# A change to a kernel

A Trainium2 kernel in raw Bass. Each change is traced through the code before it is run; then its result is given, and at the end why.

## The inputs

From the reference program:

~~~python
kernel_name = 'mk_cond_resid_d4_seqx_r2_b9a6c9'
~~~

The reference program's inputs, by name, type and shape:

~~~text
x: float32 [128, 128, 2048]
cond_128: float32 [128, 128]
fside_S_0: float32 [128]
L0_cond_weight: float32 [128, 32, 9]
L0_cond_c_weight: float32 [128, 128]
L1_cond_W0: float32 [128, 128]
L1_cond_b0: float32 [128]
L1_cond_W1: float32 [128, 128]
L1_cond_b1: float32 [128]
L1_cond_W2: float32 [128, 8]
L1_cond_b2: float32 [8]
L1_cond_weight: float32 [8, 128, 128, 1]
L1_cond_bias_k: float32 [8, 128]
L2_cond_W0: float32 [128, 128]
L2_cond_b0: float32 [128]
L2_cond_W1: float32 [128, 128]
L2_cond_b1: float32 [128]
L2_cond_W2: float32 [128, 8]
L2_cond_b2: float32 [8]
L2_cond_weight: float32 [8, 128, 128, 1]
L2_cond_bias_k: float32 [8, 128]
L3_cond_weight: float32 [128, 32, 9]
L3_cond_c_weight: float32 [128, 128]
~~~

## The kernel

This version passes the check below. Lines that stand in the diff are not repeated here, as marked.

~~~python
import concourse.bass as bass
from concourse import mybir
from contextlib import ExitStack
def cond_resid_kernel(nc: bass.Bass, a, out):
    f32, f32r = mybir.dt.float32, mybir.dt.float32r
    ALU, ACT, AX = mybir.AluOpType, mybir.ActivationFunctionType, mybir.AxisListType
    B, C, L = a["x"].shape
    GROUP = a["W0"].shape[0]
    TAPS = a["W0"].shape[1] // C
# ... lines 10 to 53 stand in the diff
        m_pair = sb("m_pair", [C, 2, C], f32r)
        m_saved = nc.dram_tensor("m_saved", [ODD, C, 2, C], f32).ap()
# ... lines 56 to 72 stand in the diff
        total = [sb(f"total{l}", [B, 1]) for l in range(2)]
# ... lines 74 to 94 stand in the diff
        small_loaded = sem("small_operands_loaded")
# ... lines 96 to 108 stand in the diff
        h2_ready = sem("hidden2_in_sbuf")
        score_done = sem("scores_in_psum")
        top_ready = sem("score_maximum_negated")
        exp_ready = sem("exponentials_ready")
        share_ready = sem("one_over_their_sum")
        att_ready = sem("attention_ready")
        diag_ready = sem("attention_on_diagonal")
        att_t_done = sem("attention_transposed_in_psum")
        att_t_ready = sem("attention_transposed_in_sbuf")
        mix_done = sem("mix_half_in_psum")
        mix_copied = sem("mix_half_in_sbuf")
        bias_l_done = sem("layer_bias_in_psum")
# ... lines 121 to 144 stand in the diff
        m_done = sem("middle_matrix_in_psum")
        m_ready = sem("middle_matrix_in_sbuf")
# ... lines 147 to 166 stand in the diff
        def halves(tile, half):
            return tile[:, half * PH // 2:(half + 1) * PH // 2, :]
        block = ctx.enter_context(nc.Block())
# ... lines 170 to 182 stand in the diff
            def spread_m(b, slot):
                sp.wait_ge(m_stored, DMA * (b + 1))
                for q in range(PH):
# ... lines 186 to 303 stand in the diff
                act.dma_start(expert[l][:, :, :], a[f"e{l}"].rearrange("k r c -> r k c")
                              ).then_inc(experts_loaded, DMA)
            act.wait_ge(small_loaded, DMA)
            for l in range(2):
# ... lines 308 to 314 stand in the diff
                                     ).then_inc(h2_ready, 1)
            for l in range(2):
                act.wait_ge(top_ready, l + 1)
                nc.scalar.activation(att[l][:, :], early[2 + l][0:B, 0:K], ACT.Exp, bias=top[l][:, :],
                                     accum_out=total[l][:, :]).then_inc(exp_ready, 1)
            for l in range(2):
                for n in range(2):
                    act.wait_ge(mix_done, 2 * l + n + 1)
                    nc.scalar.copy(mix[l][:, :, :].rearrange("p b k -> p (b k)")[:, n * N:(n + 1) * N],
                                   early[2 + n]).then_inc(mix_copied, 1)
            act.wait_ge(bias_l_done, 2)
# ... lines 326 to 385 stand in the diff
                        if k == 0:
                            wait(dve, m_done, b)
                        else:
                            dve.wait_ge(mix_ready[l], K * b + k)
                        nc.vector.scalar_tensor_tensor(mixed[l][:, :], expert[l][:, k, :],
                                                       mix[l][:, b, k:k + 1],
                                                       ident[:, :] if k == 0 else mixed[l][:, :],
# ... lines 393 to 453 stand in the diff
                for h in range(2):
                    ks = slice(h * K // 2, (h + 1) * K // 2)
                    nc.vector.tensor_tensor(vec_part[:, :, ks], mix[l][:, :, ks],
# ... lines 457 to 463 stand in the diff
                nc.vector.tensor_tensor(to[:, :], to[:, :], bias_l[:, l, :], ALU.add
                                        ).then_inc(vec_summed, 1)
# ... lines 466 to 549 stand in the diff
                for g in range(G):
                    for part, x in ((0, x1_hi), (0, x1_lo), (1, x1_hi)):
                        for q in range(PH):
                            mm = nc.tensor.matmul(tile[:, q, :], m_rows[rows_of(q), slot, g, part, :],
# ... lines 554 to 567 stand in the diff
                nc.tensor.matmul(early[l][:, 0:B], w0[l][:, :], cond_t[:, :], start=True, stop=True
                                 ).then_inc(h1_done, 1)
            for l in range(2):
                nc.tensor.matmul(early[2 + l][:, 0:B], cw[l][:, :], cond_t[:, :], start=True, stop=True
                                 ).then_inc(ctx_done, 1)
            for l in range(2):
                pe.wait_ge(h1_ready, l + 1)
                nc.tensor.matmul(early[l][:, 0:B], w1[l][:, :], h1[l][:, :], start=True, stop=True
                                 ).then_inc(h2_done, 1)
            pe.wait_ge(ident_ready, 1)
            pe.wait_ge(rows_loaded, 2 * DMA)
            pe.wait_ge(ctx_ready, 2)
            for l in range(2):
                pe.wait_ge(h2_ready, l + 1)
# ... lines 582 to 593 stand in the diff
                                    ).then_inc(att_t_done, 1)
            pe.wait_ge(exp_ready, 2)
            for l in range(2):
                pe.wait_ge(diag_ready, l + 1)
# ... lines 598 to 606 stand in the diff
                                 start=True, stop=True).then_inc(bias_l_done, 1)
            def expert_vectors(l):
                w, vector = ((expert_t, bias1), (expert[1], carried))[l]
                for k in range(K):
                    mm = nc.tensor.matmul(vec_ps[:, k // (K // 2), k % (K // 2) * B:][:, 0:B],
                                          w[:, k, :], vector[:, :], start=True, stop=True)
                mm.then_inc(vec_done, 1)
            pe.wait_ge(bias4_all, 1)
            pe.wait_ge(bias_l_ready, 1)
            pe.wait_ge(expert_t_loaded, DMA)
            expert_vectors(0)
            pe.wait_ge(mix_copied, 4)
            middle_matrix(0, banks[1])
            middle(0, 0, banks[0])
# ... lines 621 to 646 stand in the diff
    from concourse.bass_utils import run_bass_kernel_spmd
    def grouped(w):
        out_c, in_c, k = w.shape
        return w.reshape(out_c // in_c, in_c, in_c, k).transpose(2, 3, 0, 1).reshape(in_c, -1)
    v = {n: np.asarray(x) for n, x in inputs.items()}
    laid = {
        "x": v["x"],
        "W0": grouped(v["L0_cond_weight"]), "W1": grouped(v["L3_cond_weight"]),
        "e0": v["L1_cond_weight"][..., 0], "e1": v["L2_cond_weight"][..., 0].transpose(0, 2, 1),
        "e0_t": v["L1_cond_weight"][..., 0].transpose(0, 2, 1),
    }
    middle = [f"L{l + 1}_cond_" for l in range(2)]
    laid["small"] = np.concatenate(
        [v["cond_128"].T, v["fside_S_0"][:, None], *(v[n + "W0"] for n in middle),
         *(v[n + "W1"] for n in middle), v["L0_cond_c_weight"].T, v["L3_cond_c_weight"].T,
         *(v[n + "W2"] for n in middle), *(v[n + "b0"][:, None] for n in middle),
         *(v[n + "b1"][:, None] for n in middle)], axis=1)
    laid["b2"] = np.stack([v[n + "b2"] for n in middle])[None]
    laid["bias_k"] = np.stack([v[n + "bias_k"] for n in middle], axis=1)
    nc = bacc.Bacc("TRN2", target_bir_lowering=False, num_devices=1)
    arrays, args = {}, {}
    for name, x in laid.items():
        x = np.ascontiguousarray(x)
        arrays[f"in_{name}"] = x
        args[name] = nc.dram_tensor(f"in_{name}", x.shape, mybir.dt.from_np(x.dtype),
                                    kind="ExternalInput").ap()
    out = nc.dram_tensor("out", v["x"].shape, mybir.dt.from_np(v["x"].dtype),
                         kind="ExternalOutput").ap()
    cond_resid_kernel(nc, args, out)
    return run_bass_kernel_spmd(nc, [arrays], core_ids=[0]).results[0]["out"]
~~~

## The check

Each version is built for the chip and then run in the instruction-level simulator with its race detector on. The run must end, and the outputs must be finite and agree with the reference within bounds. A version can fail by a data race, a semaphore race, a deadlock, NaN or inf, wrong values, a read of memory that it has not written, or a refusal by the build. The simulator fills memory that was never written with NaN and refuses most reads of bytes that still belong to an earlier tile. The race detector takes semaphore waits and drains, with what follows from them, as order. Queue order serves between TensorE's matmuls and transposes, except in the row-tile case below; on another engine it does not order a compute instruction's write after an earlier compute instruction's read, whatever the distance. It also counts as data races, when nothing orders them, two engines on one PSUM bank and 32-partition quadrant, reads included; two matmuls from different row tiles of one tiling mode into one bank and quadrant; and two Pool instructions in which different Q7 cores both read or both write the same 16 partitions, the cores being counted from each operand's start partition. A wait on an engine's compute instruction covers its earlier compute instructions. Most reads of SBUF or PSUM bytes last written under another tensor's name are refused, padding included.

## Change 1, to the kernel above

~~~diff
--- before.py
+++ after.py
@@ -10,44 +10,26 @@
     G = C // GROUP
     PH = C // GROUP
     N = L // PH
-    BLK = (PH + TAPS - 1) // PH
-    HALO = BLK // 2
-    STRIPS = PH * BLK
+    EDGE = TAPS // 2
     K = a["e0"].shape[0]
     DMA = 16
     ODD = 2
-    out_rows = out.rearrange("b (g c) l -> b c g l", g=G)
-    def of_group(g):
-        return slice(g, G * (GROUP - 1) + g + 1, G)
     def rows_of(n):
         return slice(GROUP * n, GROUP * (n + 1))
-    def by_channel(columns):
-        return columns.rearrange("p (g c) -> p c g", g=G)
     ctx = ExitStack()
     with ctx:
         def sb(name, shape, dt=f32):
             return ctx.enter_context(nc.sbuf_tensor(name, shape, dt))
         def sem(name):
             return ctx.enter_context(nc.semaphore(name))
-        x_in = sb("x_in", [C, ODD, L])
-        x_hi = sb("x_hi", [C, PH // 2, N + 2 * HALO, 2], f32r)
-        x_lo = sb("x_lo", [C, PH // 2, N + 2 * HALO, 2], f32r)
+        x_in = sb("x_in", [C, ODD, L + 2 * EDGE])
         x1_hi = sb("x1_hi", [C, G, N], f32r)
         x1_lo = sb("x1_lo", [C, G, N], f32r)
-        x3_ch = sb("x3_ch", [C, PH, N])
-        x3_ph = sb("x3_ph", [C, G, N])
-        x3_hi = sb("x3_hi", [C, G, N + 2 * HALO], f32r)
-        x3_lo = sb("x3_lo", [C, G, N + 2 * HALO], f32r)
-        x4_ph = sb("x4_ph", [C, G, N])
-        x4_ch = sb("x4_ch", [C, PH, N])
-        x_out = sb("x_out", [C, ODD, L])
-        taps0 = sb("taps0", [C, TAPS, GROUP])
-        w0_hi = sb("w0_hi", [C, STRIPS, PH, GROUP], f32r)
-        w0_lo = sb("w0_lo", [C, STRIPS, PH, GROUP], f32r)
-        band = x_out[:, 1, 0:STRIPS * C].rearrange("r (j g o) -> r j g o", j=STRIPS, g=G)
-        w1_hi = sb("w1_hi", [C, BLK, G, C], f32r)
-        w1_lo = sb("w1_lo", [C, BLK, G, C], f32r)
+        x3 = sb("x3", [C, L + 2 * EDGE])
+        x4 = sb("x4", [C, ODD, G, N])
+        taps = [sb(f"taps{l}", [C, TAPS, G, GROUP]) for l in range(2)]
         expert = [sb(f"expert{l}", [C, K, C]) for l in range(2)]
+        expert_t = sb("expert_t", [C, K, C])
         mix = [sb(f"mix{l}", [C, B, K]) for l in range(2)]
         mixed = [sb(f"mixed{l}", [C, C]) for l in range(2)]
         m_t = sb("m_t", [C, C])
@@ -56,17 +38,18 @@
         m_rows = sb("m_rows", [C, ODD, G, 2, C], f32r)
         bias1 = sb("bias1", [C, B])
         bias_l = sb("bias_l", [C, 2, B])
-        bias4 = sb("bias4", [C, B])
         bias4_ch = sb("bias4_ch", [C, B])
+        bias4_g = sb("bias4_g", [C, G, B])
+        bias4 = sb("bias4", [C, G, B])
         bias3 = sb("bias3", [C, B])
-        bias3_ch = sb("bias3_ch", [C, B])
         carried = sb("carried", [C, B])
-        bias3_now = sb("bias3_now", [C, 1])
-        bias4_now = sb("bias4_now", [C, 1])
+        bias3_now = sb("bias3_now", [C, ODD])
+        bias4_now = sb("bias4_now", [C, ODD, G])
         ident = sb("ident", [C, C])
         ones = sb("ones", [C, C])
-        turn = sb("turn", [C, C])
         in_rank = sb("in_rank", [C, GROUP])
+        in_group = sb("in_group", [C, G])
+        spread = sb("spread", [C, PH, GROUP])
         b2 = sb("b2", [1, 2, K])
         bias_k = sb("bias_k", [K, 2, C])
         top = [sb(f"top{l}", [B, 1]) for l in range(2)]
@@ -74,21 +57,16 @@
         share = [sb(f"share{l}", [B, 1]) for l in range(2)]
         att = [sb(f"att{l}", [B, K]) for l in range(2)]
         att_t = sb("att_t", [K, 2, B])
-        att_diag = [t[0:B, :, :].rearrange("p g n -> p (g n)")[:, 0:B * K] for t in (x4_ph, x4_ch)]
-        expert_t = x3_ph[:, :, :].rearrange("p g n -> p (g n)")[:, 0:K * C].rearrange(
-            "p (k c) -> p k c", k=K)
-        vec_part = x3_ch[:, :, :].rearrange("p q n -> p (q n)")[:, 0:B * K].rearrange(
-            "p (b k) -> p b k", k=K)
-        spare = x3_ph[:, G // 2:, :].rearrange("p g n -> p (g n)")
-        small = spare[:, 0:a["small"].shape[1]]
+        att_diag = [sb(f"att_diag{l}", [B, B, K]) for l in range(2)]
+        vec_part = sb("vec_part", [C, B, K])
+        small = sb("small", list(a["small"].shape))
         columns = iter(range(small.shape[1]))
         def take(width):
             first = [next(columns) for _ in range(width)][0]
             return small[:, first:first + width]
         cond_t, side = take(B), take(1)
         w0, w1, cw, w2, b0, b1 = ([take(width) for l in range(2)] for width in (C, C, C, K, 1, 1))
-        spare = x3_ch[:, PH // 2:, :].rearrange("p q n -> p (q n)")
-        h1, h2 = ([spare[:, (2 * n + l) * B:(2 * n + l + 1) * B] for l in range(2)] for n in range(2))
+        h1, h2 = ([sb(f"h{n}_{l}", [C, B]) for l in range(2)] for n in (1, 2))
         banks = [ctx.enter_context(nc.psum_tensor(f"banks{n}", [C, PH, N], f32)) for n in range(2)]
         early = [banks[1][:, n, :] for n in range(PH)]
         vec_ps = banks[1][:, 0:2, 0:K // 2 * B]
@@ -96,13 +74,11 @@
         rows_loaded = sem("b2_and_bias_k_loaded")
         experts_loaded = sem("experts_loaded")
         expert_t_loaded = sem("transposed_experts_loaded")
-        taps0_loaded = sem("conv1_taps_loaded")
-        taps1_placed = sem("conv4_taps_placed")
-        zeroed = sem("ident_ones_halos_filled")
-        strips_zeroed = sem("conv1_weights_zeroed")
+        taps_loaded = [sem(f"taps{l}_loaded") for l in range(2)]
+        zeroed = sem("ident_ones_edges_filled")
         ident_ready = sem("identity_ready")
-        rank_ready = sem("row_in_group_mask_ready")
-        turn_ready = sem("channel_order_matrix_ready")
+        masks_ready = sem("rank_group_and_spread_masks_ready")
+        taps_ready = sem("taps_with_residual")
         h1_done = sem("hidden1_in_psum")
         h1_ready = sem("hidden1_in_sbuf")
         h2_done = sem("hidden2_in_psum")
@@ -121,24 +97,14 @@
         bias_l_ready = sem("layer_bias_in_sbuf")
         ctx_done = sem("context_in_psum")
         ctx_ready = sem("context_bias_in_sbuf")
-        bias4_done = sem("bias4_by_row_in_psum")
-        bias4_all = sem("bias4_by_row_in_sbuf")
+        bias4_g_ready = sem("bias4_by_group_ready")
+        bias4_done = sem("bias4_by_segment_row_in_psum")
+        bias4_all = sem("bias4_by_segment_row_in_sbuf")
         vec_done = sem("expert_vectors_in_psum")
         vec_weighted = sem("expert_vectors_weighted")
         vec_summed = sem("expert_vectors_summed")
-        bias3_done = sem("x3_bias_by_row_in_psum")
-        bias3_all = sem("x3_bias_by_row_in_sbuf")
-        taps0_ready = sem("conv1_taps_with_residual")
-        w0_hi_ready = sem("conv1_weights_high")
-        w0_lo_ready = sem("conv1_weights_low")
-        band_zeroed = sem("band_zeroed")
-        band_ready = sem("band_with_residual")
-        w1_hi_ready = sem("conv4_weights_high")
-        w1_lo_ready = sem("conv4_weights_low")
         x_loaded = [sem(f"x_loaded{n}") for n in range(ODD)]
-        x_hi_ready = sem("x_high_ready")
-        x_lo_ready = sem("x_low_ready")
-        conv1_done = sem("conv1_group_done")
+        conv1_done = sem("conv1_done")
         x1_high = sem("x1_half_high_ready")
         x1_split = sem("x1_half_split")
         mix_ready = [sem(f"mixed_matrix{l}_term_added") for l in range(2)]
@@ -147,20 +113,15 @@
         m_high = sem("middle_matrix_high_ready")
         m_split = sem("middle_matrix_split")
         m_stored = sem("middle_matrix_in_dram")
-        m_spread = sem("middle_matrix_spread_to_phase_rows")
+        m_spread = sem("middle_matrix_spread_to_segment_rows")
         bias3_ready = sem("x3_bias_ready")
-        mid_done = sem("middle_phase_done")
+        mid_done = sem("middle_done")
         x3_ready = sem("x3_half_evacuated")
-        x3_moved = [sem(f"x3_group{g}_moved_to_phase_rows") for g in range(G)]
-        x3_high = sem("x3_group_high_ready")
-        x3_split = sem("x3_group_split")
-        bias4_ready = sem("bias4_ready")
-        conv4_done = sem("conv4_group_done")
+        bias4_ready = sem("x4_bias_ready")
+        conv4_done = sem("conv4_done")
         x4_ready = sem("x4_half_evacuated")
-        x4_moved = sem("x4_moved_to_channel_rows")
-        x_joined = sem("x_out_half_joined")
         x_stored = [sem(f"x_stored{n}") for n in range(ODD)]
-        ALL_ZEROED = 2 + 4 * 2
+        ALL_ZEROED = 2 + 2 * ODD + 2
         def wait(eng, s, value):
             if not (isinstance(value, int) and value <= 0):
                 eng.wait_ge(s, value)
@@ -170,13 +131,8 @@
         @block.sync
         def _(sp):
             def load(b, slot):
-                wait(sp, x_lo_ready, b - 1)
-                sp.dma_start(x_in[:, slot, :], a["x"][b, :, :]).then_inc(x_loaded[slot], DMA)
-            def move_x3(b):
-                sp.wait_ge(x3_ready, 2 * b + 2)
-                for g in range(G):
-                    sp.dma_start(x3_ph[:, g, :], x3_ch[of_group(g), :, :]
-                                 ).then_inc(x3_moved[g], DMA)
+                wait(sp, conv1_done, b - 1)
+                sp.dma_start(x_in[:, slot, EDGE:L + EDGE], a["x"][b, :, :]).then_inc(x_loaded[slot], DMA)
             def save_m(b, slot):
                 sp.wait_ge(m_split, b + 1)
                 sp.dma_start(m_saved[slot, :, :, :], m_pair[:, :, :].bitcast(f32)).then_inc(m_stored, DMA)
@@ -186,118 +142,82 @@
                     sp.dma_start(m_rows[rows_of(q), slot, :, :, :].bitcast(f32),
                                  m_saved[slot, :, :, :].rearrange("(g c) t o -> c g t o", g=G)
                                  ).then_inc(m_spread, DMA)
-            def move_x4(b, half):
-                sp.wait_ge(x4_ready, 2 * b + half + 1)
-                for g in range(half * G // 2, (half + 1) * G // 2):
-                    sp.dma_start(x4_ch[of_group(g), :, :], x4_ph[:, g, :]
-                                 ).then_inc(x4_moved, DMA)
             def store(b, slot):
-                sp.wait_ge(x_joined, 2 * b + 2)
-                sp.dma_start(out_rows[b, :, :, :], x_out[:, slot, :]).then_inc(x_stored[slot], DMA)
-            def step(b, slot, first=False, load_next=True, last=False):
-                if not (first and slot == 0):
-                    move_x3(b - 1)
-                if load_next:
-                    load(b + 2, slot)
-                if not first:
+                sp.wait_ge(x4_ready, 2 * b + 2)
+                rows = out[b, :, :].rearrange("(g o) (p n) -> p o g n", g=G, p=PH)
+                for p in range(PH):
+                    sp.dma_start(rows[p], x4[rows_of(p), slot, :, :]).then_inc(x_stored[slot], DMA)
+            def step(b, slot, early=B, load_next=True, last=False):
+                if early >= 2:
                     store(b - 2, slot)
                 if not last:
                     save_m(b + 1, 1 - slot)
-                if not (first and slot == 0):
-                    move_x4(b - 1, 0)
+                if load_next:
+                    load(b + 2, slot)
                 if not last:
                     spread_m(b + 1, 1 - slot)
-                if not (first and slot == 0):
-                    move_x4(b - 1, 1)
             load(0, 0)
-            taps = a["W0"].rearrange("c (k g o) -> c k g o", k=TAPS, g=G)
-            for g in range(G):
-                sp.dma_start(taps0[rows_of(g), :, :], taps[:, :, g, :]).then_inc(taps0_loaded, DMA)
-            sp.dma_start(expert_t, a["e0_t"].rearrange("k r c -> r k c")).then_inc(expert_t_loaded, DMA)
-            load(1, 1)
-            sp.wait_ge(band_zeroed, 1)
-            taps = a["W1"].rearrange("c (k g o) -> c k g o", k=TAPS, g=G)
-            for p in range(PH):
-                rows, first = slice(p, PH * (GROUP - 1) + p + 1, PH), PH - 1 - p
-                sp.dma_start(band[rows, first:first + TAPS, :, :], taps).then_inc(taps1_placed, DMA)
+            for l in range(2):
+                for g in range(G):
+                    sp.dma_start(taps[l][rows_of(g), :, :, :],
+                                 a[f"W{l}"].rearrange("c (k g o) -> c k g o", k=TAPS, g=G)
+                                 ).then_inc(taps_loaded[l], DMA)
+                if l == 0:
+                    sp.dma_start(expert_t[:, :, :], a["e0_t"].rearrange("k r c -> r k c")
+                                 ).then_inc(expert_t_loaded, DMA)
+                    load(1, 1)
             save_m(0, 0)
             spread_m(0, 0)
             for b in range(ODD):
-                step(b, b, first=True)
+                step(b, b, early=b)
             with sp.Fori(1, B // ODD - 1) as i:
                 for odd in range(ODD):
                     step(ODD * i + odd, odd)
             for b in range(B - ODD, B):
                 step(b, b % ODD, load_next=False, last=(b == B - 1))
-            move_x3(B - 1)
-            store(B - 2, 0)
-            for half in range(2):
-                move_x4(B - 1, half)
-            store(B - 1, 1)
+            for b in range(B - ODD, B):
+                store(b, b % ODD)
             for slot in range(ODD):
-                sp.wait_ge(x_stored[slot], DMA * B // ODD)
+                sp.wait_ge(x_stored[slot], DMA * PH * B // ODD)
         @block.gpsimd
         def _(pool):
             pool.memset(ident[:, :], 0.0).then_inc(zeroed, 1)
             pool.memset(ones[:, :], 1.0).then_inc(zeroed, 1)
-            for h in (x_hi, x_lo):
-                for edge in (h[:, :, 0:HALO, :], h[:, :, N + HALO:N + 2 * HALO, :]):
-                    pool.memset(edge.bitcast(f32), 0.0).then_inc(zeroed, 1)
-            for h in (x3_hi, x3_lo):
-                for edge in (h[:, :, 0:HALO], h[:, :, N + HALO:N + 2 * HALO]):
-                    pool.memset(edge.bitcast(f32), 0.0).then_inc(zeroed, 1)
+            for row in (x_in[:, 0, :], x_in[:, 1, :], x3[:, :]):
+                for edge in (row[:, 0:EDGE], row[:, L + EDGE:L + 2 * EDGE]):
+                    pool.memset(edge, 0.0).then_inc(zeroed, 1)
             pool.wait_ge(zeroed, ALL_ZEROED)
             pool.affine_select(out=ident[:, :], in_=ident[:, :], compare_op=ALU.not_equal, fill=1.0,
                                base=0, pattern=[[-1, C]], channel_multiplier=1
                                ).then_inc(ident_ready, 1)
-            for w in (w0_hi, w0_lo):
-                pool.memset(w[:, :, :, :].bitcast(f32), 0.0).then_inc(strips_zeroed, 1)
-            pool.memset(band[:, :, :, :], 0.0).then_inc(band_zeroed, 1)
         @block.scalar
         def _(act):
-            def high_x(b, slot, turn):
-                act.wait_ge(x_loaded[slot], DMA * (turn + 1))
-                wait(act, conv1_done, G * b)
-                nc.scalar.copy(x_hi[:, :, HALO:N + HALO, :],
-                               x_in[:, slot, :].rearrange("c (n h i) -> c h n i", h=PH // 2, i=2)
-                               ).then_inc(x_hi_ready, 1)
-            def high_x1(b, tile, half):
-                if half == 0:
-                    wait(act, mid_done, PH * b)
-                act.wait_ge(conv1_done, G * b + (half + 1) * G // 2)
-                nc.scalar.copy(halves(x1_hi, half), halves(tile, half)).then_inc(x1_high, 1)
-            def join(b, slot, turn, half):
-                if half == 0:
-                    act.wait_ge(x4_moved, DMA * G * (b + 1))
-                    wait(act, x_stored[slot], DMA * turn)
-                    act.wait_ge(bias4_ready, b + 1)
-                nc.scalar.activation(halves(x_out[:, slot, :].rearrange("c (n p) -> c p n", p=PH), half),
-                                     halves(x4_ch, half), ACT.Identity, bias=bias4_now[:, :]
-                                     ).then_inc(x_joined, 1)
-            def evacuate_x4(b, tile, half):
-                if half == 0:
-                    wait(act, x4_moved, DMA * G * b)
-                act.wait_ge(conv4_done, G * b + (half + 1) * G // 2)
-                nc.scalar.copy(halves(x4_ph, half), halves(tile, half)).then_inc(x4_ready, 1)
-            def evacuate_x3(b, tile):
+            def high_x1(b, tile):
+                act.wait_ge(conv1_done, b + 1)
+                for half in range(2):
+                    nc.scalar.copy(halves(x1_hi, half), halves(tile, half)).then_inc(x1_high, 1)
+            def evacuate_x4(b, slot, turn, tile):
+                wait(act, x_stored[slot], DMA * PH * turn)
+                act.wait_ge(bias4_ready, b + 1)
+                act.wait_ge(conv4_done, b + 1)
+                for g in range(G // 2):
+                    done = nc.scalar.activation(x4[:, slot, g, :], tile[:, g, :], ACT.Identity,
+                                                bias=bias4_now[:, slot, g:g + 1])
+                done.then_inc(x4_ready, 1)
+            def evacuate_x3(b, slot, tile):
                 act.wait_ge(bias3_ready, b + 1)
-                act.wait_ge(mid_done, PH * (b + 1))
+                act.wait_ge(mid_done, b + 1)
                 for half in range(2):
-                    nc.scalar.activation(halves(x3_ch, half), halves(tile, half), ACT.Identity,
-                                         bias=bias3_now[:, :]).then_inc(x3_ready, 1)
-            def step(b, slot, turn, first=False, last=False):
-                if not first:
-                    for half in range(2):
-                        join(b - 2, slot, turn - 1, half)
-                for half in range(2):
-                    high_x1(b, banks[slot], half)
-                if not last:
-                    high_x(b + 1, 1 - slot, turn + slot)
-                if not (first and slot == 0):
-                    for half in range(2):
-                        evacuate_x4(b - 1, banks[1 - slot], half)
-                evacuate_x3(b, banks[slot])
-            act.dma_start(small, a["small"]).then_inc(small_loaded, DMA)
+                    columns = x3[:, EDGE:L + EDGE].rearrange("c (p n) -> c p n", p=PH)
+                    nc.scalar.activation(halves(columns, half), halves(tile, half), ACT.Identity,
+                                         bias=bias3_now[:, slot:slot + 1]).then_inc(x3_ready, 1)
+            def step(b, slot, turn, early=B):
+                if early >= 1:
+                    evacuate_x3(b - 1, 1 - slot, banks[1 - slot])
+                high_x1(b, banks[slot])
+                if early >= 1:
+                    evacuate_x4(b - 1, 1 - slot, turn - 1 + slot, banks[1 - slot])
+            act.dma_start(small[:, :], a["small"]).then_inc(small_loaded, DMA)
             act.dma_start(b2[:, :, :], a["b2"]).then_inc(rows_loaded, DMA)
             act.dma_start(bias_k[:, :, :], a["bias_k"]).then_inc(rows_loaded, DMA)
             for l in range(2):
@@ -308,7 +228,6 @@
                 act.wait_ge(h1_done, l + 1)
                 nc.scalar.activation(h1[l][:, :], early[l][:, 0:B], ACT.Gelu, bias=b0[l][:, :]
                                      ).then_inc(h1_ready, 1)
-            high_x(0, 0, 0)
             for l in range(2):
                 act.wait_ge(h2_done, l + 1)
                 nc.scalar.activation(h2[l][:, :], early[l][:, 0:B], ACT.Gelu, bias=b1[l][:, :]
@@ -326,60 +245,71 @@
             nc.scalar.copy(bias_l[:, :, :].rearrange("p l b -> p (l b)"), early[1][:, 2 * B:4 * B]
                            ).then_inc(bias_l_ready, 1)
             act.wait_ge(bias4_done, 1)
-            nc.scalar.copy(bias4_ch[:, :], early[0][:, 0:B]).then_inc(bias4_all, 1)
+            nc.scalar.copy(bias4[:, :, :].rearrange("p g b -> p (g b)"), early[0]).then_inc(bias4_all, 1)
             for b in range(2 * ODD):
-                step(b, b % ODD, b // ODD, first=(b < ODD))
-            with act.Fori(2, B // ODD - 1) as i:
+                step(b, b % ODD, b // ODD, early=b)
+            with act.Fori(2, B // ODD) as i:
                 for odd in range(ODD):
                     step(ODD * i + odd, odd, i)
-            for b in range(B - ODD, B):
-                step(b, b % ODD, b // ODD, last=(b == B - 1))
-            for half in range(2):
-                join(B - 2, 0, B // ODD - 1, half)
-            for half in range(2):
-                evacuate_x4(B - 1, banks[0], half)
-            for half in range(2):
-                join(B - 1, 1, B // ODD - 1, half)
+            evacuate_x3(B - 1, 1, banks[1])
+            evacuate_x4(B - 1, 1, B // ODD - 1, banks[1])
         @block.vector
         def _(dve):
             dve.wait_ge(ident_ready, 1)
             nc.vector.tensor_reduce(in_rank[:, :], ident[:, :].rearrange("p (g c) -> p c g", g=G),
-                                    AX.X, ALU.add).then_inc(rank_ready, 1)
-            nc.vector.tensor_copy(turn[:, :].rearrange("p (c g) -> p c g", g=G), by_channel(ident[:, :])
-                                  ).then_inc(turn_ready, 1)
+                                    AX.X, ALU.add).then_inc(masks_ready, 1)
+            nc.vector.tensor_reduce(in_group[:, :], ident[:, :].rearrange("p (g c) -> p g c", g=G),
+                                    AX.X, ALU.add).then_inc(masks_ready, 1)
+            dve.wait_ge(masks_ready, 2)
+            nc.vector.tensor_copy(spread[:, :, :], in_rank[:, :].unsqueeze(1).broadcast_to([C, PH, GROUP])
+                                  ).then_inc(masks_ready, 1)
+            def add_residual(l):
+                dve.wait_ge(taps_loaded[l], DMA * G)
+                centre = taps[l][:, EDGE, :, :]
+                nc.vector.tensor_tensor(centre, centre,
+                                        in_rank[:, :].unsqueeze(1).broadcast_to([C, G, GROUP]), ALU.add
+                                        ).then_inc(taps_ready, 1)
+            add_residual(0)
             dve.wait_ge(small_loaded, DMA)
-            for l, to in enumerate((bias1, bias4)):
+            for l, to in enumerate((bias1, bias4_ch)):
                 dve.wait_ge(ctx_done, l + 1)
                 nc.vector.tensor_scalar(to[:, :], early[2 + l][:, 0:B], side[:, :], None, ALU.add
                                         ).then_inc(ctx_ready, 1)
-            dve.wait_ge(taps0_loaded, DMA * G)
-            dve.wait_ge(rank_ready, 1)
-            nc.vector.tensor_tensor(taps0[:, TAPS // 2, :], taps0[:, TAPS // 2, :], in_rank[:, :], ALU.add
-                                    ).then_inc(taps0_ready, 1)
-            dve.wait_ge(taps0_ready, 1)
-            dve.wait_ge(strips_zeroed, 2)
-            for p in range(PH):
-                nc.vector.tensor_copy(w0_hi[:, p:p + TAPS, p, :], taps0[:, :, :]).then_inc(w0_hi_ready, 1)
+            dve.wait_ge(ctx_ready, 2)
+            nc.vector.tensor_tensor(bias4_g[:, :, :], bias4_ch[:, :].unsqueeze(1).broadcast_to([C, G, B]),
+                                    in_group[:, :].unsqueeze(2).broadcast_to([C, G, B]), ALU.mult
+                                    ).then_inc(bias4_g_ready, 1)
             for l in range(2):
                 dve.wait_ge(score_done, l + 1)
                 nc.vector.tensor_reduce(top[l][:, :], early[2 + l][0:B, 0:K], AX.X, ALU.max, negate=True
                                         ).then_inc(top_ready, 1)
-            for p in range(PH):
-                dve.wait_ge(w0_hi_ready, p + 1)
-                nc.vector.tensor_tensor(w0_lo[:, p:p + TAPS, p, :], taps0[:, :, :],
-                                        w0_hi[:, p:p + TAPS, p, :].bitcast(f32), ALU.subtract
-                                        ).then_inc(w0_lo_ready, 1)
-            def low_x(b, slot):
-                dve.wait_ge(x_hi_ready, b + 1)
-                nc.vector.tensor_tensor(x_lo[:, :, HALO:N + HALO, :],
-                                        x_in[:, slot, :].rearrange("c (n h i) -> c h n i", h=PH // 2, i=2),
-                                        x_hi[:, :, HALO:N + HALO, :].bitcast(f32), ALU.subtract
-                                        ).then_inc(x_lo_ready, 1)
-            def low_x1(b, tile, half):
-                dve.wait_ge(x1_high, 2 * b + half + 1)
-                nc.vector.tensor_tensor(halves(x1_lo, half), halves(tile, half),
-                                        halves(x1_hi, half).bitcast(f32), ALU.subtract
-                                        ).then_inc(x1_split, 1)
+            for l in range(2):
+                dve.wait_ge(exp_ready, l + 1)
+                nc.vector.reciprocal(share[l][:, :], total[l][:, :]).then_inc(share_ready, 1)
+                dve.wait_ge(share_ready, l + 1)
+                nc.vector.tensor_scalar(att[l][:, :], att[l][:, :], share[l][:, :], None, ALU.mult
+                                        ).then_inc(att_ready, 1)
+                dve.wait_ge(att_ready, l + 1)
+                nc.vector.tensor_tensor(att_diag[l][:, :, :],
+                                        att[l][:, :].unsqueeze(1).broadcast_to([B, B, K]),
+                                        ident[0:B, 0:B].unsqueeze(2).broadcast_to([B, B, K]), ALU.mult
+                                        ).then_inc(diag_ready, 1)
+            dve.wait_ge(att_t_done, 2)
+            nc.vector.tensor_copy(att_t[:, :, :].rearrange("k l b -> k (l b)"), early[1][0:K, 0:2 * B]
+                                  ).then_inc(att_t_ready, 1)
+            def low_x1(b, tile):
+                for half in range(2):
+                    dve.wait_ge(x1_high, 2 * b + half + 1)
+                    nc.vector.tensor_tensor(halves(x1_lo, half), halves(tile, half),
+                                            halves(x1_hi, half).bitcast(f32), ALU.subtract
+                                            ).then_inc(x1_split, 1)
+            def evacuate_x4(b, slot, turn, tile):
+                wait(dve, x_stored[slot], DMA * PH * turn)
+                dve.wait_ge(bias4_ready, b + 1)
+                dve.wait_ge(conv4_done, b + 1)
+                nc.vector.tensor_tensor(halves(x4[:, slot, :, :], 1), halves(tile, 1),
+                                        bias4_now[:, slot, G // 2:].unsqueeze(2).broadcast_to(
+                                            [C, G // 2, N]), ALU.add).then_inc(x4_ready, 1)
             def mix_experts(b):
                 for k in range(K):
                     for l in range(2):
@@ -393,61 +323,29 @@
                                                        ALU.mult, ALU.add).then_inc(mix_ready[l], 1)
             def split_m(b, tile):
                 dve.wait_ge(m_done, b + 1)
-                nc.vector.tensor_copy(m_t[:, :].rearrange("p (c g) -> p c g", g=G),
-                                      by_channel(tile[:, PH - 1, 0:C])).then_inc(m_ready, 1)
+                nc.vector.tensor_copy(m_t[:, :], tile[:, PH - 1, 0:C]).then_inc(m_ready, 1)
                 wait(dve, m_stored, DMA * b)
                 dve.wait_ge(m_ready, b + 1)
                 nc.vector.tensor_copy(m_pair[:, 0, :], m_t[:, :]).then_inc(m_high, 1)
                 dve.wait_ge(m_high, b + 1)
                 nc.vector.tensor_tensor(m_pair[:, 1, :], m_t[:, :], m_pair[:, 0, :].bitcast(f32),
                                         ALU.subtract).then_inc(m_split, 1)
-            def split_x3(b):
-                for g in range(G + 1):
-                    if g < G:
-                        dve.wait_ge(x3_moved[g], DMA * (b + 1))
-                        nc.vector.tensor_copy(x3_hi[:, g, HALO:N + HALO], x3_ph[:, g, :]
-                                              ).then_inc(x3_high, 1)
-                    if g >= 1:
-                        dve.wait_ge(x3_high, G * b + g)
-                        nc.vector.tensor_tensor(x3_lo[:, g - 1, HALO:N + HALO], x3_ph[:, g - 1, :],
-                                                x3_hi[:, g - 1, HALO:N + HALO].bitcast(f32),
-                                                ALU.subtract).then_inc(x3_split, 1)
-            def set_bias3(b):
-                wait(dve, x3_ready, 2 * b)
-                nc.vector.tensor_scalar(bias3_now[:, :], bias3_ch[:, bass.ds(b, 1)], 0.0, None, ALU.add
-                                        ).then_inc(bias3_ready, 1)
-            def set_bias4(b):
-                wait(dve, x_joined, 2 * b)
-                nc.vector.tensor_scalar(bias4_now[:, :], bias4_ch[:, bass.ds(b, 1)], 0.0, None, ALU.add
-                                        ).then_inc(bias4_ready, 1)
-            def step(b, slot, first=False, load_next=True, last=False):
-                if not (first and slot == 0):
-                    split_x3(b - 1)
-                set_bias3(b)
-                if not first:
-                    set_bias4(b - 2)
-                for half in range(2):
-                    low_x1(b, banks[slot], half)
+            def set_biases(b, slot):
+                wait(dve, x3_ready, 2 * (b - 1))
+                nc.vector.tensor_scalar(bias3_now[:, slot:slot + 1], bias3[:, bass.ds(b, 1)], 0.0, None,
+                                        ALU.add).then_inc(bias3_ready, 1)
+                wait(dve, x4_ready, 2 * (b - 1))
+                nc.vector.tensor_scalar(bias4_now[:, slot, :], bias4[:, :, b], 0.0, None,
+                                        ALU.add).then_inc(bias4_ready, 1)
+            def step(b, slot, turn, early=B, mix_next=True, last=False):
+                set_biases(b, slot)
                 if not last:
                     split_m(b + 1, banks[1 - slot])
-                    low_x(b + 1, 1 - slot)
-                if load_next:
+                if mix_next:
                     mix_experts(b + 2)
-            low_x(0, 0)
-            for l in range(2):
-                dve.wait_ge(exp_ready, l + 1)
-                nc.vector.reciprocal(share[l][:, :], total[l][:, :]).then_inc(share_ready, 1)
-                dve.wait_ge(share_ready, l + 1)
-                nc.vector.tensor_scalar(att[l][:, :], att[l][:, :], share[l][:, :], None, ALU.mult
-                                        ).then_inc(att_ready, 1)
-                dve.wait_ge(att_ready, l + 1)
-                nc.vector.tensor_tensor(att_diag[l].rearrange("p (b k) -> p b k", k=K),
-                                        att[l][:, :].unsqueeze(1).broadcast_to([B, B, K]),
-                                        ident[0:B, 0:B].unsqueeze(2).broadcast_to([B, B, K]), ALU.mult
-                                        ).then_inc(diag_ready, 1)
-            dve.wait_ge(att_t_done, 2)
-            nc.vector.tensor_copy(att_t[:, :, :].rearrange("k l b -> k (l b)"), early[1][0:K, 0:2 * B]
-                                  ).then_inc(att_t_ready, 1)
+                low_x1(b, banks[slot])
+                if early >= 1:
+                    evacuate_x4(b - 1, 1 - slot, turn - 1 + slot, banks[1 - slot])
             def carry_bias(l):
                 of, to = ((bias1, carried), (carried, bias3))[l]
                 dve.wait_ge(vec_done, l + 1)
@@ -457,7 +355,7 @@
                                             vec_ps[:, h, :].rearrange("p (k b) -> p b k", b=B),
                                             ALU.mult).then_inc(vec_weighted, 1)
                 dve.wait_ge(vec_weighted, 2 * l + 2)
-                nc.vector.tensor_reduce(to[:, :], vec_part, AX.X, ALU.add).then_inc(vec_summed, 1)
+                nc.vector.tensor_reduce(to[:, :], vec_part[:, :, :], AX.X, ALU.add).then_inc(vec_summed, 1)
                 dve.wait_ge(vec_summed, 3 * l + 1)
                 nc.vector.tensor_tensor(to[:, :], to[:, :], of[:, :], ALU.add).then_inc(vec_summed, 1)
                 dve.wait_ge(vec_summed, 3 * l + 2)
@@ -466,84 +364,41 @@
             dve.wait_ge(experts_loaded, 2 * DMA)
             dve.wait_ge(mix_copied, 4)
             mix_experts(0)
-            for half in range(2):
-                low_x1(0, banks[0], half)
+            low_x1(0, banks[0])
             split_m(0, banks[1])
             dve.wait_ge(bias_l_ready, 1)
             carry_bias(0)
             mix_experts(1)
             carry_bias(1)
-            dve.wait_ge(bias3_done, 1)
-            nc.vector.tensor_copy(bias3_ch[:, :], early[2][:, 0:B]).then_inc(bias3_all, 1)
-            dve.wait_ge(bias3_all, 1)
-            set_bias3(0)
+            dve.wait_ge(vec_summed, 6)
+            dve.wait_ge(bias4_all, 1)
+            set_biases(0, 0)
             split_m(1, banks[1])
-            low_x(1, 1)
             mix_experts(2)
-            dve.wait_ge(taps1_placed, DMA * PH)
-            for q in range(PH):
-                column = band[:, PH * HALO + PH - 1 - q, :, :]
-                same = ident[:, :].rearrange("r (o q) -> r q o", q=PH)[:, q, :]
-                nc.vector.tensor_tensor(column, column, same.unsqueeze(1).broadcast_to([C, G, GROUP]),
-                                        ALU.add).then_inc(band_ready, 1)
-            def columns_of(q):
-                return (band[:, PH - 1 - q:PH * (BLK - 1) + PH - q:PH, :, :],
-                        *(w[:, :, :, :].rearrange("r m g (o q) -> r q m g o", q=PH)[:, q]
-                          for w in (w1_hi, w1_lo)))
-            dve.wait_ge(band_ready, PH)
-            for q in range(PH):
-                whole, high, _ = columns_of(q)
-                nc.vector.tensor_copy(high, whole).then_inc(w1_hi_ready, 1)
-            for q in range(PH):
-                whole, high, low = columns_of(q)
-                dve.wait_ge(w1_hi_ready, q + 1)
-                nc.vector.tensor_tensor(low, whole, high.bitcast(f32), ALU.subtract
-                                        ).then_inc(w1_lo_ready, 1)
-            dve.wait_ge(bias4_all, 1)
+            add_residual(1)
             for b in range(1, 2 * ODD):
-                step(b, b % ODD, first=(b < ODD))
+                step(b, b % ODD, b // ODD, early=b)
             with dve.Fori(2, B // ODD - 1) as i:
                 for odd in range(ODD):
-                    step(ODD * i + odd, odd)
+                    step(ODD * i + odd, odd, i)
             for b in range(B - ODD, B):
-                step(b, b % ODD, load_next=False, last=(b == B - 1))
-            split_x3(B - 1)
-            set_bias4(B - 2)
-            set_bias4(B - 1)
+                step(b, b % ODD, b // ODD, mix_next=False, last=(b == B - 1))
+            evacuate_x4(B - 1, 1, B // ODD - 1, banks[1])
         @block.tensor
         def _(pe):
-            def conv1_strips(b, tile, strips):
-                for d in strips:
-                    shift, q = d // PH, d % PH
-                    for w, x in ((w0_hi, x_hi), (w0_hi, x_lo), (w0_lo, x_hi)):
+            def conv_taps(l, row, tile, which):
+                for t in which:
+                    for p in range(PH):
                         for g in range(G):
-                            mm = nc.tensor.matmul(
-                                tile[:, g, :], w[rows_of(g), d, :, :].rearrange("c q o -> c (q o)"),
-                                x[rows_of(g), q // 2, shift:shift + N, q % 2],
-                                start=(d == 0 and x is x_hi and w is w0_hi),
-                                stop=(d == STRIPS - 1 and w is w0_lo))
-                            if d == STRIPS - 1 and w is w0_lo:
-                                mm.then_inc(conv1_done, 1)
-            def conv1(b, tile):
-                pe.wait_ge(x_lo_ready, b + 1)
-                wait(pe, x4_ready, 2 * (b - 1))
-                conv1_strips(b, tile, range(STRIPS))
+                            mm = nc.tensor.matmul(tile[rows_of(p), g, :], taps[l][rows_of(g), t, g, :],
+                                                  row[rows_of(g), N * p + t:N * p + t + N],
+                                                  start=(t == 0), stop=(t == TAPS - 1))
+                return mm
             def middle_matrix(b, tile):
                 pe.wait_ge(mix_ready[0], K * (b + 1))
                 pe.wait_ge(mix_ready[1], K * (b + 1))
                 nc.tensor.matmul(tile[:, PH - 1, 0:C], mixed[0][:, :], mixed[1][:, :], start=True,
                                  stop=True).then_inc(m_done, 1)
-            def conv4(b, tile, m_aside):
-                for g in range(G):
-                    pe.wait_ge(x3_split, G * b + g + 1)
-                    if g == G - 1 and m_aside:
-                        pe.wait_ge(m_ready, b + 3)
-                    for m in range(BLK):
-                        for w, x in ((w1_hi, x3_hi), (w1_hi, x3_lo), (w1_lo, x3_hi)):
-                            mm = nc.tensor.matmul(tile[:, g, :], w[:, m, g, :], x[:, g, m:m + N],
-                                                  start=(m == 0 and x is x3_hi and w is w1_hi),
-                                                  stop=(m == BLK - 1 and w is w1_lo))
-                    mm.then_inc(conv4_done, 1)
             def middle(b, slot, tile):
                 pe.wait_ge(m_spread, DMA * G * (b + 1))
                 pe.wait_ge(x1_split, 2 * b + 2)
@@ -554,14 +409,22 @@
                                                   x[rows_of(q), g, :],
                                                   start=(g == 0 and part == 0 and x is x1_hi),
                                                   stop=(g == G - 1 and part == 1))
-                            if g == G - 1 and part == 1:
-                                mm.then_inc(mid_done, 1)
-            def step(b, slot, last=False):
-                conv1(b, banks[slot])
+                mm.then_inc(mid_done, 1)
+            FIRST = range(0, 4)
+            REST = range(4, TAPS)
+            def step(b, slot, turn, last=False):
+                pe.wait_ge(taps_ready, 1)
+                pe.wait_ge(x_loaded[slot], DMA * (turn + 1))
+                wait(pe, x4_ready, 2 * (b - 1))
+                conv_taps(0, x_in[:, slot, :], banks[slot], FIRST)
+                pe.wait_ge(x3_ready, 2 * b)
                 if not last:
-                    pe.wait_ge(x3_ready, 2 * b)
                     middle_matrix(b + 1, banks[1 - slot])
-                conv4(b - 1, banks[1 - slot], not last)
+                conv_taps(0, x_in[:, slot, :], banks[slot], REST).then_inc(conv1_done, 1)
+                pe.wait_ge(taps_ready, 2)
+                if not last:
+                    pe.wait_ge(m_ready, b + 2)
+                conv_taps(1, x3, banks[1 - slot], range(TAPS)).then_inc(conv4_done, 1)
                 middle(b, slot, banks[slot])
             pe.wait_ge(small_loaded, DMA)
             for l in range(2):
@@ -582,12 +445,14 @@
                 nc.tensor.matmul(early[2 + l][0:B, 0:K], h2[l][:, :], w2[l][:, :], start=True, stop=False)
                 nc.tensor.matmul(early[2 + l][0:B, 0:K], ones[0:1, 0:B], b2[:, l, :], start=False,
                                  stop=True).then_inc(score_done, 1)
-            pe.wait_ge(turn_ready, 1)
-            nc.tensor.matmul(early[0][:, 0:B], turn[:, :], bias4[:, :], start=True, stop=True
+            pe.wait_ge(bias4_g_ready, 1)
+            pe.wait_ge(masks_ready, 3)
+            nc.tensor.matmul(early[0], spread[:, :, :].rearrange("c p o -> c (p o)"),
+                             bias4_g[:, :, :].rearrange("c g b -> c (g b)"), start=True, stop=True
                              ).then_inc(bias4_done, 1)
-            pe.wait_ge(w0_lo_ready, PH)
-            pe.wait_ge(x_lo_ready, 1)
-            conv1_strips(0, banks[0], range(0, STRIPS // 2))
+            pe.wait_ge(taps_ready, 1)
+            pe.wait_ge(x_loaded[0], DMA)
+            conv_taps(0, x_in[:, 0, :], banks[0], FIRST)
             pe.wait_ge(att_ready, 2)
             for l in range(2):
                 nc.tensor.transpose(early[1][0:K, l * B:(l + 1) * B], att[l][:, :], ident[0:B, 0:B]
@@ -598,9 +463,10 @@
                 for n in range(2):
                     if l == 1:
                         pe.wait_ge(mix_copied, n + 1)
-                    nc.tensor.matmul(early[2 + n], ones[0:B, :], att_diag[l][:, n * N:(n + 1) * N],
+                    nc.tensor.matmul(early[2 + n], ones[0:B, :],
+                                     att_diag[l][:, :, :].rearrange("p b k -> p (b k)")[:, n * N:(n + 1) * N],
                                      start=True, stop=True).then_inc(mix_done, 1)
-            conv1_strips(0, banks[0], range(STRIPS // 2, STRIPS))
+            conv_taps(0, x_in[:, 0, :], banks[0], REST).then_inc(conv1_done, 1)
             pe.wait_ge(att_t_ready, 1)
             for l in range(2):
                 nc.tensor.matmul(early[1][:, (2 + l) * B:(3 + l) * B], bias_k[:, l, :], att_t[:, l, :],
@@ -621,26 +487,20 @@
             pe.wait_ge(vec_summed, 3)
             pe.wait_ge(experts_loaded, 2 * DMA)
             expert_vectors(1)
-            pe.wait_ge(vec_summed, 6)
-            nc.tensor.matmul(early[2][:, 0:B], turn[:, :], bias3[:, :], start=True, stop=True
-                             ).then_inc(bias3_done, 1)
             pe.wait_ge(m_ready, 1)
             middle_matrix(1, banks[1])
-            pe.wait_ge(x_lo_ready, 2)
-            pe.wait_ge(bias3_all, 1)
+            pe.wait_ge(vec_summed, 6)
             pe.wait_ge(m_ready, 2)
-            conv1_strips(1, banks[1], range(STRIPS))
-            pe.wait_ge(x3_ready, 2)
-            middle_matrix(2, banks[0])
-            pe.wait_ge(w1_lo_ready, PH)
-            conv4(0, banks[0], True)
-            middle(1, 1, banks[1])
+            for b in range(1, ODD):
+                step(b, b % ODD, b // ODD)
             with pe.Fori(1, B // ODD - 1) as i:
                 for odd in range(ODD):
-                    step(ODD * i + odd, odd)
+                    step(ODD * i + odd, odd, i)
             for b in range(B - ODD, B):
-                step(b, b % ODD, last=(b == B - 1))
-            conv4(B - 1, banks[0], False)
+                step(b, b % ODD, b // ODD, last=(b == B - 1))
+            pe.wait_ge(taps_ready, 2)
+            pe.wait_ge(x3_ready, 2 * B)
+            conv_taps(1, x3, banks[1], range(TAPS)).then_inc(conv4_done, 1)
 def kernel(**inputs):
     import numpy as np
     import concourse.bacc as bacc
~~~

### Trace

1. Hunks in diff order.
 - Allocation: `x_in` gains edges. The phase buffers and the strip weights `w0_*`/`w1_*` go. `x3`, `x4`, fp32 `taps[l]`, `expert_t`, `bias4_g`, `bias4`, `in_group`, `spread`, `att_diag`, `vec_part`, `small`, `h1`, `h2` get their own bytes.
 - Semaphores: `masks_ready`, `taps_ready`, `taps_loaded` and `bias4_g_ready` come in, the move and join ones and `x3_split` go; `ALL_ZEROED` changes.
 - Sync: load, store and step are rewritten.
 - Pool: memsets of edges.
 - Scalar: x3 goes straight to `x3`, half of x4 to `x4`.
 - Vector: masks, residual, biases, the other half of x4.
 - Tensor: `conv_taps` on 32-row by 32-column tiles, and a new step.

2. Sizes. The old alias of `expert_t` gives K*C <= 1024 floats before `small`, the two halves of N columns in `mix` give B*K = 2N, and `early[1][:, 2 * B:4 * B]` gives 4B <= N. With two PSUM tensors of four 512-column banks: C=128, GROUP=32, G=PH=4, N=512, L=2048, K=8, B=128. The old band centre `PH*HALO+PH-1-q` against `TAPS//2` gives TAPS=9, so EDGE=4. `early[0]` has 512 columns and `bias4` has G*B=512: equal. Large SBUF rows are x_in 16.1 KiB, x1 16, x3 8, x4 16, taps 9, experts 12, mix 8, m_rows 8, att_diag 8, vec_part 4, small about 3.6. That is far below 208 KiB.

3. Convolution arithmetic. `row[rows_of(g), N*p + t:N*p + t + N]` has its last element at 1536+8+511=2055 in a row of 2056. Data sits at EDGE, so tap t reads x[i+t-4]. Only `taps[l][rows_of(g), t, g, :]` is used, and `in_rank` adds 1 where row%32 equals o at tap EDGE=4: the residual. Output `tile[rows_of(p), g, :]` holds group g, segment p.

4. Are the tiles legal, and do row tiles meet in a bank? Operands start at 0/32/64/96 on both sides. Bank g is written by row tile g only, in both convolutions. `middle` writes bank q from `rows_of(q)`, again row tile equal to bank. Different p are column tiles in one bank, which the Trainium skill's PSUM page allows. `start=(t == 0)` clears bank g on quadrant p alone, since the zero region is bank by written quadrants; another p keeps its partial sum. Plain fp32 operands avoid the f32r forcing of col_grp that the same page mentions. No conflict.

5. Layout onward. `middle` contracts rows q (segment q) for every g, giving all channels of segment q in bank q. `m_rows` row c, index g is input channel 32g+c. Output channels are now natural, so dropping `by_channel` in `split_m` matches. x3 goes to columns EDGE+512q. The bias matmul gives sum over c of [c%32==o][c//32==g]bias4_ch[c,b], which is channel 32g+o repeated for each p. The store `"(g o) (p n) -> p o g n"` matches `x4[rows_of(p), slot, :, :]`. Values agree.

6. First reads. Pool makes 2+4+2=8 fills, equal to ALL_ZEROED, and `ident_ready` follows; PE waits `ident_ready` before any convolution, so the edges of `x_in` and `x3` are covered. `taps_ready` 1 and 2 cover both tap tensors. `masks_ready` reaches 2 before `spread` and the residual read the masks, and PE waits 3. Closed.

7. Early banks[1]. The bias4 matmul overwrites early[0] after both `h2_ready`. Before step(1) writes banks[1], PE has waited `bias4_all`, `bias_l_ready`, `mix_copied` 4, `vec_summed` 6 and `m_ready` 2. Every early reader is covered.

8. Does any step wait for itself? b=1: PE runs FIRST into banks[1], waits `x3_ready` 2. ACT's step 1 does evacuate_x3(0), needing `bias3_ready` 1 (set_biases(0)) and `mid_done` 1, both earlier. PE then does middle_matrix(2), whose mix_experts(2) waits `m_done` 2 and otherwise only Vector's own `mix_ready` counts. Then REST, `taps_ready` 2 (add_residual(1), before Vector's loop), `m_ready` 3 from split_m(2), conv4(0), middle(1). SP step 0 issued save_m(1), load(2,0) on `conv1_done` 1 and spread_m(1), so middle(1) has its matrix. Middle trip b=10: `x_loaded[0]` at 16*6, `x4_ready` 18, `x3_ready` 20, `m_ready` 12; each is produced in step 8, in step 9 or earlier in step 10. Last b=127: no middle matrix; the tail waits `x3_ready` 256 and stores B-2, B-1. Loop ranges: ACT 0..3, 4..127; Vector 1..3, 4..125, 126, 127; PE 1, 2..125, 126, 127. No cycle.

9. The removed `mid_done` wait in `high_x1`: is x1_hi overwritten while middle(b-1) reads it? `evacuate_x3(b - 1, ...)` now precedes it on ACT and waits `mid_done` b. Vector's x1_lo write waits `x1_high`, so it inherits this. Closed.

10. x3 has one buffer. evacuate_x3(b) waits `mid_done` b+1; middle(b) is queued on PE after conv4(b-1), and matmuls complete in order, so the reads have ended.

11. x4 and its two-engine semaphore. ACT reads banks 0-1, Vector banks 2-3. Can `x4_ready` 2(b-1) be met by ACT running ahead? ACT's increment for b-1 needs conv4(b-1), which follows PE's own wait for `x4_ready` 2(b-1) in step b. All earlier increments have happened by then, so no mixture. Slot reuse: turn' for b-1 is turn-1+slot; at b=5, slot 1, x4 of 4 waits 64*2 in `x_stored[0]`: stores of 0 and 2. Right; full sums of four DMAs.

12. bias4_now and bias3_now have two slots; set_biases(b) waits `x3_ready` and `x4_ready` 2(b-1), the last use by b-2. `bias4[:, :, b]` with a loop value is the same form as `mix[l][:, b, k:k+1]`.

13. x_in slot: load(b+2) waits `conv1_done` b+1, and conv1 is the only reader now. m_t: is its rewrite in split_m(b+1) after the earlier subtract? `m_done` follows `mix_ready` of mix_experts(b+1), queued on Vector after split_m(b), whose completion that wait covers. Closed.

14. `m_spread`: middle(b) waits 64(b+1), while spread_m(b+1) may be issued on `m_stored` before that wait. Could its increments stand in for spread_m(b)'s? No printed wait on `m_spread` itself awaits spread_m(b) first. The Trainium skill's DMA page warns of two DMAs in flight on one semaphore. In the old order the intervening `move_x4(b - 1, 0)` waits on conv4(b-1), also ahead of middle(b), so the change neither adds nor removes this order. The residual risk is how the detector counts increments of one queue, which the lines do not settle; the version before passes with the identical relation.

15. m_rows and m_saved reuse: save_m(b+1) follows `m_done` b+2, which PE issues after middle(b-1) and its `m_spread` wait. Ordered.

16. Weighing: no fault is certain. The open item is `m_spread`, unchanged in its order. The riskiest new access is the single `x3`, rewritten each step under conv4's reads; `act.wait_ge(mid_done, b + 1)` closes it. The forecast is a pass.

Verdict before the run: it passes the check (chance of passing: 83 in 100).

### Result

The version failed with a semaphore race.

~~~text
SemaphoreRace: Activation (I-350) increments semaphore 152:x4_half_evacuated from 255 to 256 and is not ordered after SP (I-205)'s wait for it >= 254, which can be met by DVE (I-985) (incremented it to 253) and also by this update: on hardware the wait may pass after either.
~~~

## Trying a fix

The message's SP wait for 254 on `x4_ready` is `store(126)`: it counts two increments for each of 127 elements. DVE's 253 is its half for b=126; Activation's 256 is its half for b=127. In `step(b)`, PE waits `x4_ready` 2(b-1) before conv4(b-1), so Activation's next increment follows both halves of the preceding element. The rewritten tail issues conv4(B-1) after `taps_ready` and `x3_ready` only. `x3_ready` covers Activation's 254, not DVE's 253, so Activation's two last increments could stand in for DVE's. The two-engine evacuation plus this tail sets the race off. A repair must order conv4(B-1) after both halves of B-2. PE's wait does that for both evacuators and restores the loop's relation; no other printed tail has two incrementing engines.

~~~diff
--- before.py
+++ after.py
@@ -501,4 +501,5 @@
             pe.wait_ge(taps_ready, 2)
             pe.wait_ge(x3_ready, 2 * B)
+            pe.wait_ge(x4_ready, 2 * (B - 1))
             conv_taps(1, x3, banks[1], range(TAPS)).then_inc(conv4_done, 1)
 def kernel(**inputs):
~~~

With the added wait for 254, `conv4_done` for b=127 follows both increments for b=126, so Activation's 256 follows everything SP's wait counts. No cycle arises: both halves for b=126 need conv4(126), already issued in step 127. The race appeared at the last element, so most ordering has been exercised. What remains is the final store and, chiefly, the comparison of values, which the race may have hidden. Chance of passing: 90 in 100.

The patched version passed the check.

The pass confirms that the added wait orders the last image, and that values agree; the patched version was not run on a chip. The patch cures the fault and gives up one overlap: the last convolution no longer starts beside DVE's evacuation of image 126. In the cause, "two last increments could stand in for DVE's" is false: Activation's increment for image 126 is counted rightly, and its increment for image 127 alone stands in. "A repair must order conv4(B-1) after both halves of B-2" is too strict: it is enough that Activation's increment for image 127 follows DVE's for image 126, for example by a wait on Activation before that evacuation, or that each engine has its own semaphore and SP waits on both.

## Why change 1 failed

An increment that could also meet a wait is safe if it is ordered after that wait, or after the increments that the wait counted. The message states the first half; the second is how the race detector treats a wait for at least a count. Before the change, Activation alone incremented `x4_ready` and `x_joined`, in queue order. By the overview skill page engines synchronise only through semaphores, so a chip could store a stale half of image 126.

The trace in hindsight. Step 11 went wrong. It asked the right question and closed it with "needs conv4(b-1), which follows PE's own wait for `x4_ready` 2(b-1) in step b". For image 127 that would be step 128, which does not exist; "so no mixture" was assumed for the tail.

Step 8 listed this tail's wait for 256 on `x3_ready` but tested it only for a cycle. Putting b = 128 into step 11's formula asks for 254, against the 252 last waited in `step(127)`. Step 16's forecast of a pass follows from that error.

Step 14's `m_spread` relation remains in the patched version. It was not reported, and that leaves the DMA page's warning about two DMAs sharing a semaphore unsettled for a chip.

To carry over. When a change splits one semaphore's increments between two engines, check for each wait that every increment it does not count is ordered after the wait or after the increments that it counts, and redo this for the peeled tail, where the loop step's ordering wait may be missing.
